# A change to a kernel

A Trainium2 kernel in Tile. Each change is traced through the code before it is run; then its result is given, and at the end why.

## The reference

~~~python
import numpy as np
import jax
import jax.numpy as jnp
def _softmax(x, axis=-1):
    return jax.nn.softmax(x, axis=axis)
def _gelu(x):
    return jax.nn.gelu(x, approximate=True)
def _silu(x):
    return jax.nn.silu(x)
def _sigmoid(x):
    return jax.nn.sigmoid(x)
def _layernorm(x, axis=-1, eps=1e-5):
    m = jnp.mean(x, axis=axis, keepdims=True)
    v = jnp.var(x, axis=axis, keepdims=True)
    return (x - m) / jnp.sqrt(v + eps)
def _scatter_add(tgt, idx, src, axis=0):
    return tgt.at[idx].add(src)
def _segment_sum(src, seg, n):
    return jax.ops.segment_sum(src, seg, n)
kernel_name = 'mk_adj_resnorm_d1_adj_256_13a3ee'
def setup_inputs(seed: int = 0):
    np.random.seed(seed)
    _w = jnp.asarray
    def _rec_inputs():
        import jax
        import jax.numpy as jnp
        _gk = jax.random.key(seed)
        x = 7.22e-05 + 1 * jax.random.normal(jax.random.fold_in(_gk, 1), (8, 4096, 256), jnp.float32)
        _w = (1.0 + jnp.arange(4096, dtype=jnp.float32)) ** -0.5
        _w = _w / _w.mean()
        _pij = jnp.clip(0.00195312 * _w[:, None] * _w[None, :], 0.0, 1.0)
        _a = jax.random.uniform(jax.random.fold_in(_gk, 2), (4096, 4096)) < _pij
        _a = jnp.logical_or(_a, jnp.swapaxes(_a, -1, -2))
        _a = jnp.logical_or(_a, jnp.eye(4096, dtype=bool))
        _af = _a.astype(jnp.float32)
        _af = _af * jax.random.uniform(jax.random.fold_in(_gk, 3), (4096, 4096), jnp.float32, 0.05, 0.119748)
        adj = _af
        return x, adj
    x, adj = _rec_inputs()
    def _L0_gnn_setup():
        import jax, jax.numpy as jnp
        import numpy as np
        B, N, F_IN, F_OUT = (8, 4096, 256, 256)
        key = jax.random.key(seed)
        k1, k2, k3 = jax.random.split(key, 3)
        H = jax.random.normal(k1, (B, N, F_IN), dtype=jnp.float32)
        W = jax.random.normal(k2, (F_IN, F_OUT), dtype=jnp.float32) * (1.0 / np.sqrt(F_IN))
        A = jax.random.normal(k3, (N, N), dtype=jnp.float32) * (1.414 * np.sqrt(2.0 / (N + N)))
        return {'H': H, 'W': W, 'A': A}
    _L0_gnn_all = _L0_gnn_setup()
    _L0_gnn_in = {k: v for k, v in _L0_gnn_all.items() if k in ('W', )}
    del _L0_gnn_all
    return {
        "x": x,
        "adj": adj,
        "L0_gnn_W": _L0_gnn_in["W"],
    }
def reference(x, adj, L0_gnn_W):
    import jax
    import jax.numpy as jnp
    def _L0_gnn_ref(H, W, A):
        import jax, jax.numpy as jnp
        import numpy as np
        B, N, F_IN, F_OUT = (8, 4096, 256, 256)
        HW = jnp.einsum('bnf,fo->bno', H, W)
        A_norm = jax.nn.relu((A + A.T) * 0.5)
        D = jnp.sum(A_norm, axis=1)
        D_safe = jnp.where(D > 0, D, 1.0)
        d_inv_sqrt = jnp.where(D > 0, D_safe ** (-0.5), 0.0)
        DAD = d_inv_sqrt[:, None] * A_norm * d_inv_sqrt[None, :]
        L_norm = jnp.eye(N, dtype=H.dtype) - DAD
        out = jnp.einsum('nm,bmo->bno', L_norm, HW)
        return jax.nn.relu(out)
    x = _layernorm(x + _L0_gnn_ref(x, L0_gnn_W, adj), axis=-1)
    return x
~~~

## The kernel

This version passes the check below.

~~~python
from contextlib import ExitStack, nullcontext
from itertools import chain
import concourse.bass as bass
import concourse.tile as tile
from concourse import mybir
from concourse.masks import make_identity
from concourse._compat import with_exitstack
F32 = mybir.dt.float32
AF = mybir.ActivationFunctionType
ALU = mybir.AluOpType
AX = mybir.AxisListType
BF16 = mybir.dt.bfloat16
I32 = mybir.dt.int32
U32 = mybir.dt.uint32
KINDS = [3, 1, 2, 4, 8, 12, 5, 10, 9, 6, 0]
ONE = slice(1, 5)
OFFERS = [
    (0, (1, 4), (3, 12)),
    (0, (2, 8), (3, 12)),
    (1, (1, 2), (5, 10)),
    (1, (4, 8), (5, 10)),
    (2, (1, 2), (9, 6)),
    (2, (4,), (6,)),
    (2, (8,), (9,)),
]
SEQ = [1, 2, 3, 4, 5, 6, 7, 0, *range(8, 16)]
HUB = {0, 1, 3, 6, *range(8, 15)}
CAPS = [
    [2, 3, 3, 3, 2, 1, 2, 1, 2, 1, 6],
    [1, 3, 3, 3, 2, 1, 1, 1, 2, 1, 4],
    [1, 3, 3, 2, 2, 1, 2, 2, 1, 1, 3],
    [1, 3, 3, 3, 2, 1, 1, 1, 1, 1, 2],
    [1, 3, 3, 2, 2, 2, 1, 1, 1, 1, 2],
    [1, 3, 3, 2, 2, 1, 1, 1, 1, 1, 2],
    [1, 3, 3, 2, 2, 1, 1, 1, 1, 1, 1],
    [1, 3, 3, 2, 2, 1, 1, 1, 1, 0, 2],
    [1, 1, 2, 2, 2, 1, 1, 1, 2, 1, 1],
    [1, 2, 2, 2, 2, 1, 1, 1, 1, 1, 1],
    [1, 2, 2, 2, 2, 1, 1, 1, 1, 1, 1],
    [1, 2, 2, 2, 2, 0, 1, 1, 1, 1, 1],
    [1, 2, 2, 2, 2, 1, 1, 1, 1, 0, 1],
    [1, 2, 2, 2, 2, 1, 1, 1, 1, 0, 1],
    [1, 1, 2, 2, 2, 1, 1, 1, 1, 0, 1],
    [0, 4, 4, 0, 0, 0, 0, 0, 0, 0, 1],
]
@with_exitstack
def kernel_body(
    ctx: ExitStack,
    tc: tile.TileContext,
    x: bass.AP,
    adj: bass.AP,
    w: bass.AP,
    out: bass.AP,
):
    nc = tc.nc
    B, N, F = x.shape
    FO = w.shape[1]
    P = 128
    S = 512
    A = S // P
    NS = N // S
    NB = N // P
    FC = F // P
    G = B * FO
    NU = NB // 2
    Q = 64
    QU = 4
    HOLD = 10
    RING = 12
    EPS = 1e-5
    NK = len(KINDS)
    tiles = [sum(caps) for caps in CAPS]
    first = [[sum(caps[:k]) for k in range(NK)] for caps in CAPS]
    mid = KINDS.index(4), KINDS.index(5)
    tmax = max(tiles)
    const = ctx.enter_context(tc.tile_pool(name="const", bufs=1))
    dram = ctx.enter_context(tc.tile_pool(name="dram", bufs=1, space=bass.MemoryType.DRAM))
    ident = const.tile([P, P], F32, name="ident")
    make_identity(nc, ident)
    w_sb = const.tile([P, FC, FO], F32, name="w_sb")
    nc.scalar.dma_start(w_sb, w.rearrange("(c p) o -> p c o", p=P))
    part = const.tile([P, NB, N // Q], F32, name="part")
    neg_half = const.tile([P, NB], F32, name="neg_half")
    nc.vector.memset(neg_half, -0.5)
    e = const.tile([P, NB], F32, name="e")
    r = const.tile([P, NB], F32, name="r")
    minus_r = const.tile([P, NB], F32, name="minus_r")
    a_dram = dram.tile([N + 1, N], F32, name="a_dram")
    g_dram = dram.tile([N + 1, G], F32, name="g_dram")
    zero = const.tile([NB, P], F32, name="zero")
    nc.vector.memset(zero, 0.0)
    nc.scalar.dma_start(a_dram[N : N + 1, :].rearrange("o (k q) -> (o k) q", q=P), zero)
    nc.scalar.dma_start(g_dram[N : N + 1, :].rearrange("o (k q) -> (o k) q", q=P), zero[: G // P])
    psum = ctx.enter_context(tc.tile_pool(name="psum", bufs=4, space=bass.MemoryType.PSUM))
    ipool = ctx.enter_context(tc.tile_pool(name="ipool", bufs=2))
    lists = {}
    lower = const.tile([P, P], BF16, name="lower")
    ones = const.tile([P, P], BF16, name="ones")
    nc.vector.memset(ones, 1.0)
    nc.gpsimd.affine_select(
        lower, ones, pattern=[[1, P]], compare_op=ALU.is_gt, fill=0.0, base=0, channel_multiplier=-1
    )
    iota_q = const.tile([P, P], F32, name="iota_q")
    nc.gpsimd.iota(
        iota_q, pattern=[[1, P]], base=0, channel_multiplier=0, allow_small_or_imprecise_dtypes=True
    )
    iota_p = const.tile([P, 1], F32, name="iota_p")
    nc.gpsimd.iota(
        iota_p, pattern=[[0, 1]], base=0, channel_multiplier=1, allow_small_or_imprecise_dtypes=True
    )
    jval = const.tile([P, NB], F32, name="jval")
    nc.gpsimd.iota(
        jval, pattern=[[1, NB]], base=-NB, channel_multiplier=0, allow_small_or_imprecise_dtypes=True
    )
    carry = const.tile([P, NK, NB], F32, name="carry")
    nc.vector.memset(carry, 1.0)
    nc.vector.memset(carry[:, :, 0:1], 0.0)
    kinds = const.tile([P, NK], F32, name="kinds")
    limit = const.tile([P, NU, NK], F32, name="limit")
    base = const.tile([P, NU, NK], F32, name="base")
    for k in range(NK):
        nc.gpsimd.memset(kinds[:, k : k + 1], float(KINDS[k] or -1))
        for u in range(NU):
            nc.gpsimd.memset(limit[:, u, k : k + 1], float(CAPS[u][k] * P))
            nc.gpsimd.memset(base[:, u, k : k + 1], float(first[u][k] * P + 1))
    own = const.tile([P, QU, 2], F32, name="own")
    nc.vector.memset(own, 0.0)
    for s in range(QU):
        h = slice((s % 2) * Q, (s % 2 + 1) * Q)
        nc.vector.memset(own[h, s, s // 2 : s // 2 + 1], 1.0)
    over = const.tile([P, NU], F32, name="over")
    def blocks(u):
        return min(2, NB - 1 - 2 * u)
    plan = {}
    def scan(tot, low, n, name):
        incl = ipool.tile([P, n], F32, tag=f"incl{n}", name=f"incl_{name}", bufs=1)
        nc.vector.tensor_tensor_scan(
            incl, carry.rearrange("p k m -> p (k m)")[:, :n], tot, 0.0, ALU.mult, ALU.add
        )
        pos = ipool.tile([P, n], F32, tag=f"pos{n}", name=f"pos_{name}", bufs=1)
        nc.vector.tensor_sub(pos, incl, tot)
        nc.vector.tensor_add(pos, pos, low)
        return pos, incl
    def patterns(u):
        used = ipool.tile([P, QU, NB], F32, tag="used", name=f"used_{u}", bufs=1)
        nb = blocks(u)
        if nb == 1:
            nc.vector.memset(used, 0.0)
        lo = (2 * u + 1) * 2
        nc.vector.tensor_scalar(
            used[:, : 2 * nb],
            part[:, :, lo : lo + 2 * nb].rearrange("p m s -> p s m"),
            0.0,
            None,
            ALU.is_gt,
        )
        diag = used[:, :, 2 * u + 1 : 2 * u + 1 + nb]
        nc.vector.tensor_tensor(diag, diag, own[:, :, :nb], ALU.max)
        two = ipool.tile([P, 2, NB], F32, tag="two", name=f"two_{u}", bufs=1)
        uv = used.rearrange("p (b h) m -> p b h m", b=2)
        nc.vector.scalar_tensor_tensor(two, uv[:, :, 1], 2.0, uv[:, :, 0], ALU.mult, ALU.add)
        pat = ipool.tile([P, NB], F32, tag="pat", name=f"pat_{u}")
        nc.vector.scalar_tensor_tensor(pat, two[:, 1], 4.0, two[:, 0], ALU.mult, ALU.add)
        if u in HUB:
            nc.vector.memset(pat[:, :1], 0.0)
        kind = ipool.tile([P, NK, NB], BF16, tag="kind", name=f"kind_{u}")
        nc.vector.tensor_tensor(
            kind,
            pat.unsqueeze(1).to_broadcast([P, NK, NB]),
            kinds.unsqueeze(2).to_broadcast([P, NK, NB]),
            ALU.is_equal,
        )
        plan[u] = pat, kind
    def count(u, tot, low):
        kind = plan[u][1].rearrange("p k m -> p (k m)")
        nc.tensor.matmul(tot, lhsT=ones, rhs=kind, start=True, stop=True)
        nc.tensor.matmul(low, lhsT=lower, rhs=kind, start=True, stop=True)
    def at_once(*kinds):
        at = [KINDS.index(k) for k in kinds]
        return slice(at[0], at[-1] + 1, at[-1] - at[0] or 1)
    def place(u, tot, low):
        pat, kind = plan[u]
        pos, incl = scan(tot, low, NK * NB, f"k{u}")
        yield
        pos = pos.rearrange("p (k m) -> p k m", k=NK)
        n = ONE.stop - ONE.start
        total = ipool.tile([P, NK], F32, tag="total", name=f"total_{u}", bufs=1)
        nc.vector.tensor_copy(total, incl.rearrange("p (k m) -> p k m", k=NK)[:, :, NB - 1])
        free = ipool.tile([P, NK], F32, tag="free", name=f"free_{u}", bufs=1)
        nc.vector.tensor_tensor(free, total, limit[:, u], ALU.min)
        nc.vector.tensor_add(free, free, base[:, u])
        nc.vector.tensor_tensor(total, total, limit[:, u], ALU.max)
        ends = ipool.tile([P, NK], F32, tag="ends", name=f"ends_{u}", bufs=1)
        nc.vector.tensor_add(ends, base[:, u], limit[:, u])
        upto = ipool.tile([P, 4, n], F32, tag="upto", name=f"upto_{u}", bufs=1)
        nc.vector.tensor_copy(upto[:, 0], limit[:, u, ONE])
        off = ipool.tile([P, 4, n], F32, tag="off", name=f"off_{u}", bufs=1)
        nc.vector.tensor_copy(off[:, 0], base[:, u, ONE])
        for s, ones_, twos in OFFERS:
            k, t = at_once(*ones_), at_once(*twos)
            c = slice(k.start - ONE.start, k.stop - ONE.start, k.step)
            nc.vector.tensor_sub(off[:, s + 1, c], free[:, t], upto[:, s, c])
            nc.vector.tensor_sub(upto[:, s + 1, c], ends[:, t], off[:, s + 1, c])
            nc.vector.tensor_tensor(upto[:, s + 1, c], upto[:, s + 1, c], total[:, k], ALU.min)
            nc.vector.tensor_add(free[:, t], upto[:, s + 1, c], off[:, s + 1, c])
        upper = ipool.tile([P, NK], F32, tag="upper", name=f"upper_{u}", bufs=1)
        nc.vector.tensor_copy(upper, limit[:, u])
        nc.vector.tensor_copy(upper[:, ONE], upto[:, 3])
        fits = ipool.tile([P, NK, NB], F32, tag="fits", name=f"fits_{u}", bufs=1)
        nc.vector.tensor_tensor(
            fits, pos, upper.unsqueeze(2).to_broadcast([P, NK, NB]), ALU.is_lt
        )
        step = ipool.tile([P, 3, n], F32, tag="step", name=f"step_{u}", bufs=1)
        nc.vector.tensor_sub(step, off[:, 1:], off[:, :3])
        way = ipool.tile([P, n, NB], F32, tag="way", name=f"way_{u}", bufs=1)
        for s in range(3):
            more = way if s == 0 else ipool.tile([P, QU, NB], F32, tag="used", name=f"more_{u}_{s}", bufs=1)
            nc.vector.tensor_tensor(
                more, pos[:, ONE], upto[:, s].unsqueeze(2).to_broadcast([P, n, NB]), ALU.is_ge
            )
            nc.vector.tensor_tensor(
                more, more, step[:, s].unsqueeze(2).to_broadcast([P, n, NB]), ALU.mult
            )
            if s > 0:
                nc.vector.tensor_add(way, way, more)
        nc.vector.tensor_add(pos[:, ONE], pos[:, ONE], way)
        nc.vector.tensor_tensor(fits, fits, kind, ALU.mult)
        nc.vector.tensor_tensor(
            pos, pos, base[:, u].unsqueeze(2).to_broadcast([P, NK, NB]), ALU.add
        )
        nc.vector.tensor_tensor(pos, pos, fits, ALU.mult)
        slot = ipool.tile([P, NB], F32, tag="slot", name=f"slot_{u}", bufs=4)
        nc.vector.tensor_reduce(slot, pos.rearrange("p k m -> p m k"), AX.X, ALU.add)
        none = ipool.tile([P, NB], F32, tag="none", name=f"none_{u}", bufs=1)
        nc.vector.tensor_scalar(none, slot, 0.0, None, ALU.is_equal)
        rest = ipool.tile([P, NB], BF16, tag="rest", name=f"rest_{u}", bufs=4)
        nc.vector.scalar_tensor_tensor(rest, pat, 0.0, none, ALU.is_gt, ALU.mult)
        plan[u] = slot, rest
    def count_rest(u, tot, low):
        rest = plan[u][1]
        nc.tensor.matmul(tot, lhsT=ones, rhs=rest, start=True, stop=True)
        nc.tensor.matmul(low, lhsT=lower, rhs=rest, start=True, stop=True)
    def place_rest(u, tot, low):
        slot, rest = plan[u]
        pos, incl = scan(tot, low, NB, f"r{u}")
        yield
        room = CAPS[u][KINDS.index(0)] * P
        nc.vector.tensor_scalar(over[:, u : u + 1], incl[:, NB - 1 : NB], float(room), None, ALU.is_gt)
        fits = ipool.tile([P, NB], F32, tag="fits1", name=f"fits1_{u}", bufs=1)
        nc.vector.scalar_tensor_tensor(fits, pos, float(room), rest, ALU.is_lt, ALU.mult)
        nc.vector.scalar_tensor_tensor(
            pos, pos, float(first[u][KINDS.index(0)] * P + 1), fits, ALU.add, ALU.mult
        )
        nc.vector.tensor_add(slot, slot, pos)
        ip = ipool.tile([P, NB], I32, tag="ip", name=f"ip_{u}", bufs=1)
        nc.vector.tensor_scalar(ip, slot, -1.0, None, ALU.add)
        digit = ipool.tile([P, NB], I32, tag="digit", name=f"digit_{u}", bufs=1)
        at = ipool.tile([P, 2, NB], F32, tag="at", name=f"at_{u}", bufs=4)
        nc.vector.tensor_single_scalar(digit, ip, 7, ALU.arith_shift_right)
        nc.vector.tensor_copy(at[:, 0], digit)
        nc.vector.tensor_single_scalar(digit, ip, P - 1, ALU.bitwise_and)
        nc.vector.tensor_copy(at[:, 1], digit)
        plan[u] = at
    def spread(u, hot, inn, val):
        at, t = plan[u], tiles[u]
        plan[u] = hot, val
        for m in range(0, NB, NB // 4):
            ms = slice(m, m + NB // 4)
            nc.vector.tensor_tensor(
                hot[:, ms],
                iota_q.unsqueeze(1).to_broadcast([P, NB // 4, P]),
                at[:, 1, ms].unsqueeze(2).to_broadcast([P, NB // 4, P]),
                ALU.is_equal,
            )
            yield
        nc.vector.tensor_tensor(
            inn[:, :, :t],
            iota_q[:, :t].unsqueeze(1).to_broadcast([P, NB, t]),
            at[:, 0, :].unsqueeze(2).to_broadcast([P, NB, t]),
            ALU.is_equal,
        )
        nc.vector.tensor_tensor(
            val[:, :, 0, :t], inn[:, :, :t], jval.unsqueeze(2).to_broadcast([P, NB, t]), ALU.mult
        )
        nc.vector.tensor_scalar(val[:, :, 1, :t], inn[:, :, :t], iota_p, None, ALU.mult)
    def collect(u, pl):
        hot, val = plan[u]
        for m in range(NB):
            nc.tensor.matmul(
                pl,
                lhsT=hot[:, m, :],
                rhs=val[:, m, :, : tiles[u]],
                start=(m == 0),
                stop=(m == NB - 1),
            )
    def index(u, pl):
        t = tiles[u]
        low = ipool.tile([P, tmax], F32, tag="low", name=f"low_{u}")
        nc.vector.tensor_copy(low[:, :t], pl[:, 1, :])
        nc.vector.scalar_tensor_tensor(low[:, :t], pl[:, 0, :], float(P), low[:, :t], ALU.mult, ALU.add)
        gi = ipool.tile([P, tmax], U32, tag="gi", name=f"gi_{u}", bufs=3)
        nc.vector.tensor_scalar(gi[:, :t], low[:, :t], float(N), None, ALU.add)
        ai = ipool.tile([P, tmax], U32, tag="ai", name=f"ai_{u}", bufs=3)
        m0, m1 = first[u][mid[0]], first[u][mid[1]]
        if blocks(u) == 1:
            m0 = m1 = t
        for ts, n, k in (
            (slice(0, m0), NB, 2 * u + 1),
            (slice(m0, m1), NB, 2 * u + 2),
            (slice(m1, t), NU, u),
        ):
            if ts.start == ts.stop:
                continue
            nc.vector.tensor_scalar(
                ai[:, ts], low[:, ts], float(n), float(N * n + k), ALU.mult, ALU.add
            )
        plan[u] = gi, ai
        yield
    def run(steps):
        for _ in steps:
            pass
    blocks_pool = ctx.enter_context(tc.tile_pool(name="adj", bufs=4))
    with (
        tc.tile_pool(name="sym", bufs=3) as spool,
        tc.tile_pool(name="xin", bufs=2) as xpool,
        tc.tile_pool(name="stat1", bufs=2) as stat1,
        ExitStack() as holds,
    ):
        hpool = {
            m: holds.enter_context(tc.tile_pool(name=f"hold_{m}", bufs=1)) for m in range(NB - HOLD, NB)
        }
        strips = holds.enter_context(tc.tile_pool(name="strips", bufs=10))
        def load_adj(i, j):
            t = blocks_pool.tile([P, A, S], F32, tag="adj", name=f"adj_{i}_{j}")
            nc.sync.dma_start(
                t,
                adj[i * S : (i + 1) * S, j * S : (j + 1) * S].rearrange("(a p) s -> p a s", p=P),
            )
            return t
        def symmetrise(i, j, tij, tji, sym):
            for a in range(A):
                pt = psum.tile([P, S], F32, tag="b0", name=f"tr_{i}_{j}_{a}")
                for c in range(A):
                    ins = nc.tensor.transpose(
                        pt[:, c * P : (c + 1) * P], tji[:, c, a * P : (a + 1) * P], ident
                    )
                done_pe.append(ins.ins)
                nc.vector.tensor_add(sym[:, a, :], pt, tij[:, a, :])
                yield
        def keep(i, j, sym, diag):
            nc.scalar.activation(sym, sym, AF.Relu, scale=0.5)
            nc.vector.tensor_reduce(
                part[:, i * A : (i + 1) * A, j * S // Q : (j + 1) * S // Q],
                sym.rearrange("p a (c q) -> p a c q", q=Q),
                AX.X,
                ALU.add,
            )
            nc.scalar.dma_start(
                a_dram[i * S : (i + 1) * S, j * S : (j + 1) * S].rearrange("(a p) s -> p a s", p=P), sym
            )
            if i == j:
                for a in range(A):
                    nc.gpsimd.tensor_copy(diag[:, a, :], sym[:, a, a * P : (a + 1) * P])
        def degrees(i):
            ms = slice(i * A, (i + 1) * A)
            deg = stat1.tile([P, A], F32, tag="deg", name=f"deg_{i}")
            none = stat1.tile([P, A], F32, tag="none", name=f"none_{i}")
            nc.vector.tensor_reduce(deg, part[:, ms, :], AX.X, ALU.add)
            nc.vector.tensor_scalar(none, deg, 0.0, None, ALU.is_le)
            nc.vector.tensor_add(e[:, ms], deg, none)
            nc.gpsimd.tensor_tensor(r[:, ms], e[:, ms], neg_half[:, :A], ALU.pow)
            nc.vector.tensor_scalar(minus_r[:, ms], r[:, ms], -1.0, None, ALU.mult)
        def lower_diagonal(i, diag):
            ms = slice(i * A, (i + 1) * A)
            minus_e = stat1.tile([P, A], F32, tag="minus_e", name=f"minus_e_{i}")
            nc.vector.tensor_scalar(minus_e, e[:, ms], -1.0, None, ALU.mult)
            for a in range(A):
                m = i * A + a
                nc.vector.scalar_tensor_tensor(
                    diag[:, a, :], ident, minus_e[:, a : a + 1], diag[:, a, :], ALU.mult, ALU.add
                )
                nc.gpsimd.dma_start(
                    a_dram[m * P : (m + 1) * P, m * P : (m + 1) * P], diag[:, a, :]
                )
        held = {}
        lead = [psum.tile([P, S], F32, tag="b1", name=f"lead_{c}") for c in range(G // S)]
        done = []
        done_pe = []
        waiting = []
        loads = []
        def load(t, source):
            with tc.issue_after(loads[-1]) if loads else nullcontext():
                loads.append(nc.gpsimd.dma_start(t, source).ins)
        def fetch(m):
            t = strips.tile([P, P], F32, tag="strip", name=f"strip_{m}")
            load(t, a_dram[m * P : (m + 1) * P, :P])
            return t
        def multiply(m, g, strip):
            for c in range(G // S):
                nc.tensor.matmul(
                    lead[c],
                    lhsT=strip,
                    rhs=g[:, c * S : (c + 1) * S],
                    start=not done,
                    stop=len(done) == NB - 1,
                    skip_group_check=True,
                )
                yield
            done.append(m)
        def form(m, known, alone=False):
            H = B // 2
            xin = []
            for h in range(2):
                t = xpool.tile([P, H, F], F32, tag="xin", name=f"xin_{m}_{h}", bufs=3)
                source = x[h * H : (h + 1) * H, m * P : (m + 1) * P, :].rearrange("b p f -> p b f")
                if alone:
                    load(t, source)
                else:
                    nc.sync.dma_start(t, source)
                xin.append(t)
            xt = xpool.tile([P, B, FC, P], F32, tag="xt", name=f"xt_{m}", bufs=1)
            for b in range(0, B, 2):
                pt = psum.tile([P, 2, FC, P], F32, tag="b0", name=f"xtr_{m}_{b}")
                for k in range(2):
                    for c in range(FC):
                        nc.tensor.transpose(pt[:, k, c, :], xin[b // H][:, b % H + k, c * P : (c + 1) * P], ident)
                nc.scalar.copy(xt[:, b : b + 2], pt)
                yield
            if known:
                g = xpool.tile([P, G], F32, tag="g", name=f"gt_{m}")
            else:
                g = hpool[m].tile([P, G], F32, name=f"held_{m}")
            for b in range(0, B, 2):
                pg = psum.tile([P, 2 * FO], F32, tag="b0", name=f"pg_{m}_{b}")
                for k in range(2):
                    for c in range(FC):
                        ins = nc.tensor.matmul(
                            pg[:, k * FO : (k + 1) * FO],
                            lhsT=xt[:, b + k, c, :],
                            rhs=w_sb[:, c, :],
                            start=(c == 0),
                            stop=(c == FC - 1),
                        )
                done_pe.append(ins.ins)
                to = g[:, b * FO : (b + 2) * FO]
                if known:
                    nc.scalar.mul(to, pg, r[:, m : m + 1])
                else:
                    nc.scalar.copy(to, pg)
                yield
            if known:
                nc.scalar.dma_start(g_dram[m * P : (m + 1) * P, :], g)
                waiting.append((m, g, fetch(m)))
            else:
                held[m] = g
        def release(m):
            g = held.pop(m)
            if m % 2:
                nc.vector.tensor_scalar(g, g, r[:, m : m + 1], None, ALU.mult)
            else:
                nc.scalar.mul(g, g, r[:, m : m + 1])
            nc.scalar.dma_start(g_dram[m * P : (m + 1) * P, :], g)
            waiting.append((m, g, fetch(m)))
        diags = {}
        def release_all(i):
            for m in range(i * A, (i + 1) * A):
                if m in held:
                    release(m)
            lower_diagonal(i, diags.pop(i))
        known, early = [], list(range(NB - HOLD, NB))
        credit = 0.0
        due = []
        def run_due(flush=False):
            for d in due:
                d[0] -= 1
            while due and (flush or due[0][0] <= 0):
                _, fn, args = due.pop(0)
                fn(*args)
        def count_place(u):
            tot = psum.tile([P, NK * NB], F32, tag="b0", name=f"tot_{u}")
            low = psum.tile([P, NK * NB], F32, tag="b0", name=f"low_{u}")
            count(u, tot, low)
            run(place(u, tot, low))
        def count_place_rest(u):
            pr = psum.tile([P, 2, NB], F32, tag="b0", name=f"pr_{u}")
            count_rest(u, pr[:, 0], pr[:, 1])
            run(place_rest(u, pr[:, 0], pr[:, 1]))
        def collect_index(u):
            pl = psum.tile([P, 2, tiles[u]], F32, tag="b0", name=f"pl_{u}")
            collect(u, pl)
            run(index(u, pl))
        def spread_early(u):
            hot = spool.tile([P, A, S], F32, tag="sym", name=f"hot_{u}")
            mixed = blocks_pool.tile([P, A, S], F32, tag="adj", name=f"mixed_{u}")
            mixed = mixed.rearrange("p a s -> p (a s)")
            n = NB * tmax
            return spread(
                u,
                hot.rearrange("p a s -> p (a s)").bitcast(BF16).rearrange("p (m q) -> p m q", q=P),
                mixed[:, :n].rearrange("p (m t) -> p m t", t=tmax),
                mixed[:, n : 2 * n].bitcast(BF16).rearrange("p (m k t) -> p m k t", k=2, t=tmax),
            )
        for i in range(NS):
            diag = stat1.tile([P, A, P], F32, tag="diag", name=f"diag_{i}")
            for j in range(i, NS):
                tij = load_adj(i, j)
                tji = load_adj(j, i) if j > i else tij
                parts = [(i, j, tij, tji)] + ([(j, i, tji, tij)] if j > i else [])
                parts = [(p, spool.tile([P, A, S], F32, tag="sym", name=f"sym_{p[0]}_{p[1]}")) for p in parts]
                credit += (1.0 if j > i else 0.5) * (1 if i < 4 else 2)
                beside = [multiply(*args) for args in waiting]
                waiting.clear()
                products = len(beside)
                some = i < NS - 2 or i == j
                while some and credit >= 1.0 and (known or early):
                    beside.append(form(known.pop(0), True, i >= 4) if known else form(early.pop(0), False))
                    credit -= 1.0
                    some = i < NS - 2
                credit = min(credit, 1.0)
                for p, sym in parts:
                    for _ in symmetrise(*p, sym):
                        pass
                if i == NS - 1:
                    release_all(i - 1)
                    beside = beside[products:] + beside[:products]
                for n, b in enumerate(beside):
                    with tc.issue_after(done_pe[-1]) if i == NS - 1 and n < 2 else nullcontext():
                        for _ in b:
                            pass
                for (rows, cols, _, _), sym in parts:
                    keep(rows, cols, sym, diag)
                run_due()
            degrees(i)
            diags[i] = diag
            if i != NS - 2:
                release_all(i)
            known += range(i * A, min((i + 1) * A, NB - HOLD))
            if i == 1:
                for n, u in enumerate(SEQ[:2]):
                    patterns(u)
                    due += [[2 + n, count_place, (u,)], [4 + n, count_place_rest, (u,)]]
                due.sort(key=lambda d: d[0])
            elif i == 2:
                for n, u in enumerate(SEQ[2:4]):
                    patterns(u)
                    due.append([1 + n, count_place, (u,)])
                due.append([3, count_place_rest, (SEQ[2],)])
            elif i < 5 and i > 2:
                pieces = spread_early(SEQ[i - 3])
                for n in range(5):
                    due.append([1 + n // 2, next, (pieces, None)])
                due.append([4, collect_index, (SEQ[i - 3],)])
        run_due(True)
        for m in known:
            for _ in form(m, True):
                pass
        for args in sorted(waiting, key=lambda args: args[0] >= NB - HOLD):
            for _ in multiply(*args):
                pass
    def residual(i, engine):
        xr = blocks_pool.tile([P, B, F], F32, tag="adj", name=f"xr_{i}")
        engine.dma_start(xr, x[:, i * P : (i + 1) * P, :].rearrange("b p f -> p b f"))
        return xr
    def evict(i, py, ypool):
        y = ypool.tile([P, B, FO], F32, tag="y", name=f"y_{i}", bufs=1)
        for c in range(G // S):
            nc.scalar.activation(
                y.rearrange("p b o -> p (b o)")[:, c * S : (c + 1) * S],
                py[c],
                AF.Relu,
                scale=minus_r[:, i : i + 1],
            )
        return y
    def moments(i, y, z, stat):
        nc.vector.tensor_add(z, z, y)
        return statistics(i, z, stat)
    def statistics(i, z, stat, tag=""):
        n = z.shape[1]
        stats = stat.tile([P, n, 6], F32, tag=f"stats{n}", name=f"stats_{i}{tag}")
        mv = stat.tile([P, n, 2], F32, tag=f"mv{n}", name=f"mv_{i}{tag}")
        rstd = stat.tile([P, n], F32, tag=f"rstd{n}", name=f"rstd_{i}{tag}")
        for b in range(n):
            nc.vector.bn_stats(stats[:, b, :], z[:, b, :])
        for b in range(n):
            nc.vector.bn_aggr(mv[:, b, :], stats[:, b, :])
        nc.vector.tensor_scalar(rstd, mv[:, :, 1], EPS, None, ALU.add)
        return mv, rstd
    def inverse_root(i, v, stat):
        n = v.shape[1]
        half = stat.tile([P, n], F32, tag="half", name=f"half_{i}")
        bits = stat.tile([P, n], I32, tag="bits", name=f"bits_{i}")
        root = stat.tile([P, n], F32, tag="root", name=f"root_{i}")
        nc.vector.tensor_single_scalar(bits, v.bitcast(I32), 1, ALU.arith_shift_right)
        nc.vector.tensor_copy(half, bits)
        nc.vector.tensor_scalar(root.bitcast(I32), half, -1.0, float(0x5F3759DF), ALU.mult, ALU.add)
        for _ in range(3):
            nc.vector.tensor_mul(half, root, root)
            nc.vector.scalar_tensor_tensor(half, half, -0.5, v, ALU.mult, ALU.mult)
            nc.vector.scalar_tensor_tensor(root, half, 1.5, root, ALU.add, ALU.mult)
        return root
    def normalise(i, z, mv, rstd):
        for b in range(B):
            nc.vector.tensor_scalar(
                z[:, b, :],
                z[:, b, :],
                mv[:, b, 0:1],
                rstd[:, b : b + 1],
                ALU.subtract,
                ALU.mult,
            )
        nc.sync.dma_start(out[:, i * P : (i + 1) * P, :].rearrange("b p f -> p b f"), z)
    a_rows = a_dram.rearrange("j (c q) -> (j c) q", q=P)
    a_pairs = a_dram.rearrange("j (c q) -> (j c) q", q=2 * P)
    def targets(u, kind):
        if kind == 0:
            kind = 15 if blocks(u) == 2 else 3
        out = []
        for b in range(2):
            h = kind >> 2 * b & 3
            if h:
                out.append((b, {1: slice(0, Q), 2: slice(Q, P), 3: slice(0, P)}[h]))
        return out
    def steps_of(u):
        of = {k: list(range(f, f + c)) for k, f, c in zip(KINDS, first[u], CAPS[u])}
        groups = []
        for one, two in ((1, 2), (0, None), (3, None), (6, None), (9, None), (5, 10), (12, None), (4, 8)):
            a, b = of[one], of.get(two, [])
            groups.append(
                [[(k, ts[n]) for k, ts in ((one, a), (two, b)) if n < len(ts)] for n in range(max(len(a), len(b)))]
            )
        few, all_rows = groups[:2]
        all_rows += [[(0, -1)]] * (u in HUB)
        if len(all_rows) < 4:
            return few + all_rows + list(chain.from_iterable(groups[2:]))
        mixed = [s for n in range(max(len(few), len(all_rows))) for s in few[n : n + 1] + all_rows[n : n + 1]]
        return mixed + list(chain.from_iterable(groups[2:]))
    with (
        tc.tile_pool(name="ypool", bufs=2) as ypool,
        tc.tile_pool(name="rows", bufs=RING + 2) as apool,
        ExitStack() as gath,
    ):
        ring = [
            gath.enter_context(tc.tile_pool(name=f"gath_{k}", bufs=1)).tile([P, G], F32, name=f"g{k}")
            for k in range(RING)
        ]
        hub = gath.enter_context(tc.tile_pool(name="hub", bufs=1)).tile([P, G], F32, name="g_hub")
        hub_loads = []
        ring_tiles = []
        lpool = gath.enter_context(tc.tile_pool(name="spread", bufs=1))
        stat = gath.enter_context(tc.tile_pool(name="stat", bufs=3))
        steps = [(u, step) for u in SEQ for step in steps_of(u)]
        order = [(u, k, t) for u, step in steps for k, t in step]
        got = {}
        engines = {
            "pe": mybir.EngineType.PE,
            "act": mybir.EngineType.Activation,
            "dve": mybir.EngineType.DVE,
            "pool": mybir.EngineType.Pool,
        }
        def queue(engine):
            traced = reversed(nc.cur_bb.bb.instructions)
            return tc.issue_after(next(i for i in traced if i.engine == engines[engine]))
        def gather(n):
            if n >= len(order):
                return
            u, kind, t = order[n]
            both = len(targets(u, kind)) == 2
            at = apool.tile([P, 2 * P], F32, tag="a", name=f"ga_{u}_{t % tmax}")
            if t < 0:
                if not hub_loads:
                    with queue("pool"):
                        hub_loads.append(nc.gpsimd.dma_start(hub, g_dram[:P, :]))
                with queue("pool"):
                    nc.gpsimd.dma_start(at, a_dram[:P, (2 * u + 1) * P : (2 * u + 3) * P])
                got[u, t] = (at, hub)
                return
            gi, ai = plan[u]
            with queue("pool"):
                nc.gpsimd.indirect_dma_start(
                    out=at if both else at[:, :P],
                    out_offset=None,
                    in_=a_pairs if both else a_rows,
                    in_offset=bass.IndirectOffsetOnAxis(ap=ai[:, t : t + 1], axis=0),
                    element_offset=P if both else 0,
                )
            n = len(ring_tiles)
            gt = ring[n % RING]
            ring_tiles.append(gt)
            with queue("pool"):
                nc.gpsimd.indirect_dma_start(
                    out=gt,
                    out_offset=None,
                    in_=g_dram,
                    in_offset=bass.IndirectOffsetOnAxis(ap=gi[:, t : t + 1], axis=0),
                    bounds_check=N if n < RING else N - 1,
                    oob_is_err=False,
                )
            got[u, t] = (at, gt)
        later = []
        def after(n, fn, *args):
            later.append((n, fn, args))
        def run_later(by):
            ready = [l for l in later if l[0] <= by]
            later[:] = [(n - by, fn, args) for n, fn, args in later if n > by]
            for _, fn, args in ready:
                fn(*args)
        u = SEQ[0]
        xr = {i: residual(i, nc.sync) for i in (0, *range(2 * u + 1, 2 * u + 1 + blocks(u)))}
        for n in range(RING):
            gather(n)
        n = RING
        py = {0: lead}
        left = {}
        def finish_last(i):
            z, banks = xr.pop(i), py.pop(i)
            y = ypool.tile([P, B, FO], F32, tag="y", name=f"y_{i}", bufs=1)
            n = S // FO
            parts = [slice(c * n, (c + 1) * n) for c in range(G // S)]
            for c, bs in enumerate(parts):
                with queue("act"):
                    nc.scalar.activation(
                        y[:, bs].rearrange("p b o -> p (b o)"),
                        banks[c],
                        AF.Relu,
                        scale=minus_r[:, i : i + 1],
                    )
            with queue("pool"):
                nc.gpsimd.tensor_add(z[:, parts[0]], z[:, parts[0]], y[:, parts[0]])
            with queue("dve"):
                nc.vector.tensor_add(z[:, parts[1]], z[:, parts[1]], y[:, parts[1]])
            stats = []
            for c in range(len(parts) + 1):
                if c < len(parts):
                    if c == 2:
                        with queue("dve"):
                            nc.vector.tensor_add(z[:, parts[3]], z[:, parts[3]], y[:, parts[3]])
                    with queue("dve"):
                        mv, rstd = statistics(i, z[:, parts[c]], stat, f"_{c}")
                    if c == 0:
                        with queue("pool"):
                            nc.gpsimd.tensor_add(z[:, parts[2]], z[:, parts[2]], y[:, parts[2]])
                    with queue("pool"):
                        nc.gpsimd.tensor_tensor(rstd, rstd, neg_half[:, :n], ALU.pow)
                    stats.append((mv, rstd))
                if c == 0:
                    continue
                bs, (mv, rstd) = parts[c - 1], stats[c - 1]
                shift = stat.tile([P, n], F32, tag="shift", name=f"shift_{c - 1}")
                with queue("dve"):
                    nc.vector.scalar_tensor_tensor(shift, mv[:, :, 0], -1.0, rstd, ALU.mult, ALU.mult)
                for b in range(n):
                    nc.scalar.activation(
                        y[:, bs.start + b, :],
                        z[:, bs.start + b, :],
                        AF.Identity,
                        bias=shift[:, b : b + 1],
                        scale=rstd[:, b : b + 1],
                    )
                nc.sync.dma_start(out[bs, i * P : (i + 1) * P, :].rearrange("b p f -> p b f"), y[:, bs])
        def finish(i):
            if i == NB - 1:
                finish_last(i)
                return
            with queue("act"):
                y = evict(i, py.pop(i), ypool)
            def rest():
                z = xr.pop(i)
                with queue("dve"):
                    mv, var = moments(i, y, z, stat)
                with queue("dve"):
                    rstd = inverse_root(i, var, stat)
                def end():
                    in_turn(normalise, i, z, mv, rstd)
                after(3, end)
            after(1, rest)
        def residuals(rows):
            for i in rows:
                with queue("act"):
                    xr[i] = residual(i, nc.scalar)
        ahead = {u: {k: SEQ[n + k] for k in (2, 3, 4) if n + k < NU} for n, u in enumerate(SEQ)}
        def prepare(u):
            if 2 in ahead[u]:
                v = ahead[u][2]
                in_turn(
                    run,
                    spread(
                        v,
                        lpool.tile([P, NB, P], BF16, tag="hot", name=f"hot_{v}", bufs=1),
                        lpool.tile([P, NB, tmax], F32, tag="inn", name=f"inn_{v}", bufs=1),
                        lpool.tile([P, NB, 2, tmax], BF16, tag="val", name=f"val_{v}", bufs=1),
                    ),
                )
            if 4 in ahead[u]:
                in_turn(patterns, ahead[u][4])
        def lists(u):
            one = psum.tile([P, S], F32, tag="b0", name=f"lists0_{u}")
            two = psum.tile([P, S], F32, tag="b0", name=f"lists1_{u}")
            w = NK * NB
            tot, low = one[:, :w], two[:, :w]
            pr = one[:, w : w + 2 * NB].rearrange("p (k m) -> p k m", k=2)
            reads = []
            with queue("pe"):
                if 4 in ahead[u]:
                    count(ahead[u][4], tot, low)
                if 3 in ahead[u]:
                    count_rest(ahead[u][3], pr[:, 0], pr[:, 1])
                if 2 in ahead[u]:
                    v = ahead[u][2]
                    pl = two[:, w : w + 2 * tiles[v]].rearrange("p (k t) -> p k t", k=2)
                    collect(v, pl)
                    reads.append(index(v, pl))
            if 3 in ahead[u]:
                reads.append(place_rest(ahead[u][3], pr[:, 0], pr[:, 1]))
            if 4 in ahead[u]:
                reads.append(place(ahead[u][4], tot, low))
            def read(last):
                for steps in reads:
                    in_turn(next, steps, None)
                if last:
                    for steps in reads:
                        in_turn(run, steps)
            after(1, read, False)
            after(6, read, True)
        def in_turn(fn, *args):
            with queue("dve"):
                fn(*args)
        finish(0)
        side = None
        for q, (u, step) in enumerate(steps):
            new = q == 0 or steps[q - 1][0] != u
            last = q + 1 == len(steps) or steps[q + 1][0] != u
            if new:
                after(6, prepare, u)
                if q > 0:
                    after(10 if u != SEQ[-1] else 4, residuals, range(2 * u + 1, 2 * u + 1 + blocks(u)))
                left = {}
                for v, st in steps[q:]:
                    if v == u:
                        for k, t in st:
                            for b, _ in targets(u, k):
                                left[b] = left.get(b, 0) + 1
                begun = set()
                for b in range(blocks(u)):
                    py[2 * u + 1 + b] = []
            work = [(b, rows, *got[u, t]) for m in range(2) for k, t in step for b, rows in targets(u, k)[m : m + 1]]
            if work[0][1] == side != slice(0, P):
                work.reverse()
            side = work[-1][1]
            for b in sorted({wk[0] for wk in work}):
                if not py[2 * u + 1 + b]:
                    py[2 * u + 1 + b] = [
                        psum.tile([P, S], F32, tag=f"b{b}", name=f"py_{u}_{b}_{c}") for c in range(G // S)
                    ]
            fresh = []
            for b, rows, at, gt in work:
                hs = {(b, h) for h in range(2) if rows.start <= h * Q < rows.stop}
                assert not hs & begun or hs <= begun
                fresh.append(not hs & begun)
                begun |= hs
                left[b] -= 1
            for c in range(G // S):
                for (b, rows, at, gt), new_rows in zip(work, fresh):
                    both = any(len(targets(u, k)) == 2 for k, t in step)
                    off = b * P if both else 0
                    n_rows = rows.stop - rows.start
                    by = P // 4 if n_rows == Q and u >= 8 else n_rows
                    for lo in range(rows.start, rows.stop, by):
                        with queue("pe"):
                            nc.tensor.matmul(
                                py[2 * u + 1 + b][c][lo : lo + by, :],
                                lhsT=at[:, off + lo : off + lo + by],
                                rhs=gt[:, c * S : (c + 1) * S],
                                start=new_rows,
                                stop=left[b] == 0,
                                skip_group_check=True,
                            )
            for k, t in step:
                gather(n)
                n += 1
            run_later(sum(1 + (rows == slice(0, P)) for _, rows, _, _ in work))
            for b in {wk[0] for wk in work}:
                if left[b] == 0:
                    finish(2 * u + 1 + b)
                    if b == 0:
                        after(2, lists, u)
        while later:
            run_later(1)
    anyf = ipool.tile([P, 1], F32, tag="anyf", name="anyf")
    nc.vector.tensor_reduce(anyf, over, AX.X, ALU.max)
    anyi = ipool.tile([P, 1], I32, tag="anyi", name="anyi")
    nc.vector.tensor_copy(anyi, anyf)
    short = nc.values_load(anyi[0:1, 0:1], min_val=0, max_val=1)
    with tc.If(short > 0):
        with (
            tc.tile_pool(name="full", bufs=3) as full,
            tc.tile_pool(name="ypool3", bufs=2) as ypool,
            tc.tile_pool(name="stat3", bufs=3) as stat,
        ):
            for i in range(NB):
                lt = full.tile([P, NB, P], F32, tag="l", name=f"l_{i}", bufs=2)
                nc.sync.dma_start(
                    lt, a_dram[:N, i * P : (i + 1) * P].rearrange("(m p) q -> p m q", p=P)
                )
                py = [psum.tile([P, S], F32, tag="b0", name=f"pz_{i}_{c}") for c in range(G // S)]
                for m in range(NB):
                    gt = full.tile([P, G], F32, tag="g", name=f"gf_{i}_{m}", bufs=4)
                    nc.sync.dma_start(gt, g_dram[m * P : (m + 1) * P, :])
                    for c in range(G // S):
                        nc.tensor.matmul(
                            py[c],
                            lhsT=lt[:, m, :],
                            rhs=gt[:, c * S : (c + 1) * S],
                            start=(m == 0),
                            stop=(m == NB - 1),
                        )
                y = evict(i, py, ypool)
                z = residual(i, nc.scalar)
                mv, var = moments(i, y, z, stat)
                normalise(i, z, mv, inverse_root(i, var, stat))
_INS = ["x", "adj", "L0_gnn_W"]
_OUTS = [((8, 4096, 256), "float32")]
def kernel(**inputs):
    import numpy as _np
    import concourse.bacc as _bacc
    import concourse.tile as _tile
    from concourse import mybir as _mybir
    from concourse.bass_utils import run_bass_kernel_spmd as _run
    nc = _bacc.Bacc("TRN2", target_bir_lowering=False, num_devices=1)
    arrays, args = {}, []
    for name in _INS:
        a = _np.ascontiguousarray(inputs[name])
        arrays[f"in_{name}_dram"] = a
        args.append(nc.dram_tensor(f"in_{name}_dram", a.shape, _mybir.dt.from_np(a.dtype), kind="ExternalInput").ap())
    for i, (shape, dtype) in enumerate(_OUTS):
        dt = _mybir.dt.from_np(_np.dtype(dtype))
        args.append(nc.dram_tensor(f"out_{i}_dram", shape, dt, kind="ExternalOutput").ap())
    with _tile.TileContext(nc) as tc:
        kernel_body(tc, *args)
    r = _run(nc, [arrays], core_ids=[0])
    got = tuple(r.results[0][f"out_{i}_dram"] for i in range(len(_OUTS)))
    return got[0]
~~~

## The check

Each version is built for the chip and then run in the instruction-level simulator with its race detector on. The run must end, and the outputs must be finite and agree with the reference within bounds. A version can fail by a data race, a semaphore race, a deadlock, NaN or inf, wrong values, a read of memory that it has not written, or a refusal by the build. The simulator fills memory that was never written with NaN and refuses most reads of bytes that still belong to an earlier tile. Tile gives a tile its slot at its first write; tiles of one tag take their slots in the order in which the code first writes them, while other ready work may be reordered; a deadlock over slots is found when the kernel is built.

## Change 1, to the kernel above

~~~diff
--- before.py
+++ after.py
@@ -67,6 +67,7 @@
     QU = 4
     HOLD = 10
     RING = 12
+    KP = 2
     EPS = 1e-5
     NK = len(KINDS)
     tiles = [sum(caps) for caps in CAPS]
@@ -825,6 +826,7 @@
             with queue("dve"):
                 fn(*args)
         finish(0)
+        wrote = {}
         side = None
         for q, (u, step) in enumerate(steps):
             new = q == 0 or steps[q - 1][0] != u
@@ -858,22 +860,36 @@
                 fresh.append(not hs & begun)
                 begun |= hs
                 left[b] -= 1
+            few = all(rows.stop - rows.start < P for _, rows, _, _ in work)
+            nk = KP if few else 1
             for c in range(G // S):
-                for (b, rows, at, gt), new_rows in zip(work, fresh):
-                    both = any(len(targets(u, k)) == 2 for k, t in step)
-                    off = b * P if both else 0
-                    n_rows = rows.stop - rows.start
-                    by = P // 4 if n_rows == Q and u >= 8 else n_rows
-                    for lo in range(rows.start, rows.stop, by):
+                for kp in range(nk):
+                    cc = (c + kp * (G // S) // nk) % (G // S)
+                    ps = slice(kp * P // nk, (kp + 1) * P // nk)
+                    for (b, rows, at, gt), new_rows in zip(work, fresh):
+                        both = any(len(targets(u, k)) == 2 for k, t in step)
+                        off = b * P if both else 0
                         with queue("pe"):
-                            nc.tensor.matmul(
-                                py[2 * u + 1 + b][c][lo : lo + by, :],
-                                lhsT=at[:, off + lo : off + lo + by],
-                                rhs=gt[:, c * S : (c + 1) * S],
-                                start=new_rows,
-                                stop=left[b] == 0,
+                            ins = nc.tensor.matmul(
+                                py[2 * u + 1 + b][cc][rows, :],
+                                lhsT=at[ps, off + rows.start : off + rows.stop],
+                                rhs=gt[ps, cc * S : (cc + 1) * S],
+                                start=new_rows and c < (G // S) // nk,
+                                stop=left[b] == 0 and c >= (nk - 1) * (G // S) // nk,
                                 skip_group_check=True,
-                            )
+                            ).ins
+                        if nk == 1:
+                            wrote.clear()
+                        else:
+                            key = 2 * u + 1 + b, cc, rows.start
+                            before = wrote.get(key)
+                            if before is not None and before[0] != kp:
+                                tc.add_manual_dep(
+                                    ins, before[1].name,
+                                    mybir.DependencyInfo(mybir.DependencyClass.Sync, mybir.DependencyReason.DATA),
+                                    reason="one bank, two row tiles",
+                                )
+                            wrote[key] = kp, ins
             for k, t in step:
                 gather(n)
                 n += 1
~~~

### Trace

1. The hunks in order.
   - `KP = 2` is a new constant.
   - `wrote = {}` is created after `finish(0)`. It maps a key to `(kp, ins)`.
   - `few` and `nk` are set per step.
   - The matmul loop gains `kp`, the bank index `cc` and the partition slice `ps`. It loses `by` and the `lo` loop. `start` and `stop` now depend on `c`.
   - The `else` branch adds a Sync edge between matmuls with equal `(row block, cc, rows.start)` and different `kp`. The `nk == 1` branch clears `wrote`.
   - Touched memory: PSUM tiles `py_*` (tags b0 and b1, four banks each), `at` [128, 256] and `gt` [128, 2048]. No pool, tag or tile size changes.

2. Which steps are `few`? `targets` gives half rows for kinds 1, 2, 4, 8, 5, 10, 9 and 6, and full rows for 3, 12 and 0. The groups in `steps_of` never mix the two, and kind 0 maps to 15 or 3. So a step is either wholly 64-row or wholly 128-row. No 128-column output is paired with a 64-row contraction.

3. Do the two halves cover every bank and partition? `G // S` is 2048/512 = 4, with `nk = 2`.
   - c=0: kp0 writes bank 0 from partitions 0:64; kp1 writes bank 2 from 64:128.
   - c=1: kp0 writes bank 1; kp1 writes bank 3.
   - c=2: kp0 writes bank 2; kp1 writes bank (2+2)%4 = 0.
   - c=3: kp0 writes bank 3; kp1 writes bank 1.

   Each bank receives both halves once. With `nk = 1`, `cc = c`, `ps = 0:128`, and `(c + 0) % 4` restores the old order. The sum is complete.

4. Does `start` fall on the first write of a bank? It is `new_rows and c < 2`, so banks 0 and 1 start with kp0 and banks 2 and 3 with kp1, each at its first visit. The second visits, c=2 and 3, have start False and accumulate. `stop` is `c >= (1 * 4) // 2 = 2`, the second visits. With `nk = 1` the tests are c<4 and c>=0, always true.

   The Trainium skill's PSUM page says a first matmul clears the bank times the 32-partition quadrants it writes. Rows 0:64 clear quadrants 0 and 1; rows 64:128 clear 2 and 3. The two halves of one block keep separate bits.

5. Can one step write the same half of a block twice, with both writes fresh? Pair (1, 2) gives b0 0:64 and b0 64:128. Pair (5, 10) gives each of the four halves once. Pair (4, 8) gives the two halves of b1; kinds 9 and 6 one half of each block. `work.reverse()` changes order only. No duplicate exists.

6. Are the operands legal and written? A 64-row contraction at partition 0 or 64, into output partitions 0 or 64, gives tile positions (0 or 64, 0 or 64). `lhsT` and `rhs` use the same `ps`. Output is 512 fp32, one bank. The columns `off + rows.start` to `off + rows.stop` equal those of the old `lo` loop. For one-target kinds `at[:, :P]` is gathered and `off` is 0; for two-target kinds all 256 columns are. All 128 partitions of `gt` come from the gather or its ring predecessor, as before. No unwritten byte is newly read.

7. Can two row tiles write one bank at once? This is the new hazard: kp0 and kp1 use different row groups, so queue order alone is insufficient. For key (i, 0, 0): kp0 at c=0 records (0, ins); kp1 at c=2 finds 0 != 1 and gets a Sync edge. The next few step's kp0 at c=0 finds 1 != 0 and gets another. For bank 2 the sequence is kp1, kp0, kp1, kp0, each with an edge. So every pair of neighbouring writes to one bank and half is joined, across steps as well. `wrote` outlives the step, which is needed here.

8. What of a full step between? `wrote.clear()` drops the record. The full matmul uses all 128 contraction partitions, so it shares row groups with both 64-row tiles, and the next half matmul shares them with it. The TensorE page of the Trainium skill says matmuls start and end in program order, with concurrency coming from disjoint tiles. On that reading the chain through the full matmul likely holds on the chip; whether the race detector credits it is open.

9. The key includes `rows.start`. With two targets at c=2, kp0 rows 0:64 in bank 2 waits for kp1 rows 0:64 of c=0, but not for kp1 rows 64:128 in that bank. These sit in different quadrants. The skill's measured collision for row tiles is bank times quadrant, although the vendor sentence it quotes speaks of a bank. On the measured rule this closes; on a bank-only rule it would not. It remains the weakest place.

10. Could the edge make a cycle? `ins` is later than `before[1]`, and `queue("pe")` holds the PE order. An edge from the later instruction naming its predecessor agrees with that order. A PE wait on an earlier PE completion needs no later instruction. The argument order is that of a call whose builder body is not printed, so nothing more rests on it.

11. Readers and slot reuse. `evict` and `finish_last` read each bank after all its writes, tracked as before; `finish` is called after the step's loop. New row blocks use new keys, and a reused bank waits for its ACT reader. `lists` writes other tiles with 128-partition operands. The dependence of `gather` on the last read of `at` and `gt` still follows both partition halves, since both are traced before it. No wait was removed with the `lo` loop.

12. Weighing. Sums, flags, quadrants and operands all close. The riskiest access is the second row tile's write into a bank the first has just written; it is closed by `if before is not None and before[0] != kp:` with its Sync edge. The residual doubt is a bank-wide conflict between different halves, or a same-engine edge yielding no wait; either would appear as a race. The forecast is that the version passes.

Verdict before the run: it passes the check (chance of passing: 68 in 100).

### Result

The version failed with a data race.

~~~text
PsumBankConflict: PSUM bank conflict (core 0): PE WRITE(py_1_0_2_5260) and the earlier PE WRITE(py_1_0_2_5260) both use PSUM bank 5, partitions 0-31, and nothing orders them: the earlier instruction is PE instruction #2335 and engine PE is only synchronized with PE instructions through #2300. PSUM collision: two Tensor Engine matmuls from different row tiles (stationary operands at SBUF partitions 64 and 0, tiling mode 64x64) write the same PSUM bank quadrant (partitions 0-63 and 0-63) without ordering. The PE array runs different row tiles of one tiling mode concurrently; on trn2 this is NRT error 1004 (PSUM_COLLISION) at 4 or more fp32 columns per matmul and silently wrong sums at 1-2 columns.
Prior Instruction I-5264 :  PE Matmult out=[dt.float32@py_1_0_2_5260_set:[[512, 64], [1, 512]]] in=[dt.float32@g0_5112_set+132096:[[2048, 64], [1, 512]], dt.float32@ga_1_1_5173_set+16384:[[256, 64], [1, 64]]] start_tensor_calc=True stop_tensor_calc=False tile_size=(64, 64) tile_position=(64, 0) 
Current Instruction I-5270 :  PE Matmult out=[dt.float32@py_1_0_2_5260_set:[[512, 64], [1, 512]]] in=[dt.float32@g0_5112_set+1024:[[2048, 64], [1, 512]], dt.float32@ga_1_1_5173_set:[[256, 64], [1, 64]]] start_tensor_calc=False stop_tensor_calc=False tile_size=(64, 64) tile_position=(0, 0) 
~~~

## Trying a fix

I-5264 is the kp=1 write of bank 2 at c=0, from partition 64; I-5270 is the kp=0 write at c=2, from partition 0. Both write rows 0:64 of py_1_0_2. Two works per half put six matmuls between them. The `tc.add_manual_dep` edge of step 7 joins exactly this pair, yet PE is synchronized only through #2300, before #2335. Likely a Sync edge between two PE matmuls yields no wait, the doubt in step 12. The split in `ps` set the hazard off. A repair needs a completion wait through another engine wherever the row tile changes, across steps too. `wrote.clear()` would drop that wait after a full step, so it goes as well.

~~~diff
--- before.py
+++ after.py
@@ -870,6 +870,12 @@
                         both = any(len(targets(u, k)) == 2 for k, t in step)
                         off = b * P if both else 0
+                        if nk > 1:
+                            key = 2 * u + 1 + b, cc, rows.start
+                            if wrote.get(key, kp) != kp:
+                                with queue("dve"):
+                                    nc.vector.tensor_copy(e[rows, :1], py[2 * u + 1 + b][cc][rows, :1])
+                            wrote[key] = kp
                         with queue("pe"):
-                            ins = nc.tensor.matmul(
+                            nc.tensor.matmul(
                                 py[2 * u + 1 + b][cc][rows, :],
                                 lhsT=at[ps, off + rows.start : off + rows.stop],
@@ -878,17 +884,5 @@
                                 stop=left[b] == 0 and c >= (nk - 1) * (G // S) // nk,
                                 skip_group_check=True,
-                            ).ins
-                        if nk == 1:
-                            wrote.clear()
-                        else:
-                            key = 2 * u + 1 + b, cc, rows.start
-                            before = wrote.get(key)
-                            if before is not None and before[0] != kp:
-                                tc.add_manual_dep(
-                                    ins, before[1].name,
-                                    mybir.DependencyInfo(mybir.DependencyClass.Sync, mybir.DependencyReason.DATA),
-                                    reason="one bank, two row tiles",
-                                )
-                            wrote[key] = kp, ins
+                            )
             for k, t in step:
                 gather(n)
~~~

The copy waits for the earlier matmul whose output it reads, and the next matmul waits for the copy before overwriting those bytes. Both waits are data dependences between engines that Tile tracks. `e` is dead by then, so no space is added. New risks are a read inside an open accumulation group, a rule on full against half row tiles, and more cross-engine waits. They follow trace order, so a deadlock is unlikely and a pass is likelier than not. Chance of passing: 72 in 100.

The patched version passed the check.

The pass confirms that a copy on the vector engine between the two writes supplies the missing wait; the patched version was not run on a chip. The fault is cured. "put six matmuls between them" is false: I-5270 is the sixth matmul after I-5264, so five lie between. "A repair needs a completion wait through another engine" is too strict: a PSUM tile of its own for each row tile, with the two halves added afterwards, would also keep the row tiles apart; that was not tried. Given up is some overlap: where the row tile changes, the next matmul now waits for a copy in DVE's queue. Removing `wrote.clear()` was not tested alone; full-to-half changes without a copy keep queue order.

## Why change 1 failed

Tile gives two TensorE instructions on one bank of one PSUM tile queue order only, and queue order does not cover different row tiles of one tiling mode that write the same bank quadrant. Here the completion wait came from a data dependence through another engine. Before the change each matmul contracted all 128 partitions, hence one row tile.

On a chip, simultaneous row-tile writes give error 1004 by the Trainium skill's PSUM page; whether writes six matmuls apart overlap is not settled.

The trace in hindsight. Step 7 went wrong: "So every pair of neighbouring writes to one bank and half is joined". The edges are requested, but it assumed that a Sync edge between two PE instructions becomes a wait. Step 9 repeats it: "kp0 rows 0:64 in bank 2 waits for kp1 rows 0:64 of c=0" is false, and those two writes are the reported pair. Step 10 rests on the same assumption when it speaks of "A PE wait on an earlier PE completion". That both ends come from `nc.tensor.matmul` was visible before the run; that the requested edge gives no wait is what the message shows. Whether that is because both ends are on one engine or because of the order of the call's arguments is not settled, since the builder's body is not printed.

Step 12 named "a same-engine edge yielding no wait" as residual doubt, and the missing wait is what the message reports, yet the step forecast a pass. Its statement that the second row tile's write "is closed by" the `before[0] != kp` test with its Sync edge is false: that is the very write the message reports as unordered. Step 9 put the weakest place in different halves of a bank; the message names the same half.

Steps 3 and 4 hold: banks, positions and start flags match the message. Step 8's chain across a full step also rested on queue order; no message tests it.

To carry over. When a contraction is split into row tiles that write the same quadrant of a PSUM bank, give each row tile its own PSUM tile or check that the ordering becomes a real semaphore wait: in this Tile kernel a manual Sync edge from PE to PE left the writes to queue order alone, while dependences through another engine did order them.
